# A change to a kernel

A Trainium2 kernel in raw Bass. Each change is traced through the code before it is run; then its result is given, and at the end why.

## The inputs

The reference program's inputs, by name, type and shape:

~~~text
L0_attn_hidden_states: float32 [16, 512, 256]
L0_attn_in_proj_w: float32 [1024, 256]
L0_attn_conv_w: float32 [512, 64, 4]
L0_attn_conv_b: float32 [512]
L0_attn_ln_g: float32 [512]
L0_attn_ln_b: float32 [512]
L0_attn_fc_w: float32 [256, 512]
L0_attn_fc_b: float32 [256]
L0_attn_cproj_w: float32 [512, 256]
L0_attn_cproj_b: float32 [512]
L0_attn_out_w: float32 [256, 512]
L0_ffn_wf: float32 [256, 256]
L0_ffn_uf: float32 [256, 256]
L0_ffn_bf: float32 [256]
L0_ffn_wi: float32 [256, 256]
L0_ffn_ui: float32 [256, 256]
L0_ffn_bi: float32 [256]
L0_ffn_wc: float32 [256, 256]
L0_ffn_uc: float32 [256, 256]
L0_ffn_bc: float32 [256]
L0_ffn_wo: float32 [256, 256]
L0_ffn_uo: float32 [256, 256]
L0_ffn_bo: float32 [256]
L0_ffn_in_c: float32 [256]
L0_c: float32 [16, 256]
L0_wmod: float32 [256, 1536]
L1_attn_w_qkv: float32 [256, 768]
L1_attn_w_out: float32 [256, 256]
L1_attn_head_scales: float32 [16]
L1_attn_head_dirs: float32 [16, 8]
L1_ffn_Wr: float32 [256, 8]
L1_ffn_br: float32 [8]
L1_ffn_W_up: float32 [4, 256, 682]
L1_ffn_b_up: float32 [4, 682]
L1_ffn_W_down: float32 [8, 682, 256]
L1_ffn_b_down: float32 [8, 256]
L1_c: float32 [16, 256]
L1_wmod: float32 [256, 1536]
~~~

## The kernel

This version passes the check below. Parts that the changes do not touch are left out, as marked.

~~~python
from contextlib import ExitStack
import numpy as np
import concourse.bass as bass
from concourse import mybir
F32 = mybir.dt.float32
F32R = mybir.dt.float32r
BF16 = mybir.dt.bfloat16
I32 = mybir.dt.int32
U32 = mybir.dt.uint32
ALU = mybir.AluOpType
ACT = mybir.ActivationFunctionType
AX = mybir.AxisListType
P = 128
NB = 16
T = 512
TT = T // P
D = 256
DK = D // P
NT = NB * TT
INNER = 512
IK = INNER // P
# ... lines 22 to 24 left out
SHIFT_A, SCALE_A, GATE_A, SHIFT_B, SCALE_B, GATE_B = 0, 2, 4, 6, 8, 10
class Signal:
    def __init__(self, ctx, nc, name, per=1, before=0):
        self.sem = ctx.enter_context(nc.semaphore(name))
        self.per, self.before = per, before
    def __call__(self, i, k):
        return self.sem, i * self.per + (self.before + k)
# ... lines 32 to 35 left out
def program(nc, t, out):
    with ExitStack() as outer:
        def keep(name, shape, dt=F32):
            return outer.enter_context(nc.sbuf_tensor(name, shape, dt))
        ps = outer.enter_context(nc.psum_tensor("psum", [P, 8, BANK], F32))
        mem = {
            "x": keep("x_residual", [P, NT, D]),
            "ident": keep("ident", [P, P]),
            "mod0": keep("mod0", [P, 12, NB]),
            "mod1": keep("mod1", [P, 12, NB]),
            "neg_half": keep("neg_half", [P, TT]),
# ... lines 47 to 62 left out
        def sb(name, shape, dt=F32):
            return ctx.enter_context(nc.sbuf_tensor(name, shape, dt))
        def sem(name):
            return ctx.enter_context(nc.semaphore(name))
# ... lines 67 to 70 left out
        mod = [mem["mod0"], mem["mod1"]]
        loaded, consts, silu_done, mod_done, raw, signed = (
            sem(n) for n in ("md_loaded", "md_consts", "md_silu", "md_product", "md_raw", "md_signed"))
        block = ctx.enter_context(nc.Block())
        @block.sync
        def _(sp):
            for l in range(2):
                sp.dma_start(cT[l][:, :, :], t[f"L{l}_cT"].rearrange("(k p) b -> p k b", p=P)).then_inc(loaded, 16)
                sp.dma_start(wmod[l][:, :, :], t[f"L{l}_wmod"].rearrange("(k p) n -> p k n", p=P)).then_inc(loaded, 16)
            sp.dma_start(mem["ident"][:, :], t["ident"]).then_inc(loaded, 16)
            sp.wait_ge(loaded, 5 * 16)
        @block.scalar
        def _(act):
            act.wait_ge(loaded, 5 * 16)
            for l in range(2):
                act.activation(silu_c[l][:, :, :], cT[l][:, :, :], ACT.Silu).then_inc(silu_done, 1)
        @block.tensor
        def _(pe):
            for l in range(2):
                pe.wait_ge(silu_done, l + 1)
                for j in range(12):
                    for k in range(DK):
                        last = pe.matmul(ps[:, l, j * NB:(j + 1) * NB], wmod[l][:, k, j * P:(j + 1) * P],
                                         silu_c[l][:, k, :], start=(k == 0), stop=(k == DK - 1))
                last.then_inc(mod_done, 1)
# ... lines 96 to 120 left out
        def sb(name, shape, dt=F32):
            return ctx.enter_context(nc.sbuf_tensor("mw_" + name, shape, dt))
        def sem(name):
            return ctx.enter_context(nc.semaphore("mw_" + name))
# ... lines 125 to 135 left out
        x_in, big, small = sem("x"), sem("big"), sem("small")
        scaled, consts, folded, hi, comb = (sem(n) for n in ("scaled", "consts", "folded", "hi", "comb"))
        block = ctx.enter_context(nc.Block())
# ... lines 139 to 209 left out
    x, ident, mod = mem["x"], mem["ident"], mem["mod0"]
    with ExitStack() as ctx:
        def sb(name, shape, dt=F32):
            return ctx.enter_context(nc.sbuf_tensor(name, shape, dt))
        def pair(name, shape):
            return sb(name + "_hi", shape, F32R), sb(name + "_lo", shape, F32R)
        def signal(name, per=1, before=0):
            return Signal(ctx, nc, "mx_" + name, per, before)
# ... lines 218 to 226 left out
        ones = sb("ones", [P, P], F32R)
# ... lines 228 to 233 left out
        var_eps = sb("var_eps", [P, TT])
        rstd = sb("rstd", [P, TT])
# ... lines 236 to 239 left out
        gate = sb("gate", [P, IK, T])
# ... lines 241 to 254 left out
        s_stat, s_mom, s_eps = signal("stat", TT), signal("moments", TT), signal("eps")
        s_pow, s_xn = signal("rstd"), signal("xn", TT)
        lnt, hTf, hTh, hTl = signal("ln_turned"), signal("hT_full", DK), signal("hT_hi", DK), signal("hT_lo", DK)
        hp, hh, hl = signal("h_product", IK), signal("h_hi", IK), signal("h_lo", IK)
        gp, gs = signal("gate_product", IK), signal("gate_silu", IK)
# ... lines 260 to 265 left out
        block = ctx.enter_context(nc.Block())
# ... lines 267 to 353 left out
        def _(pe):
            pe_turn_ln(pe, 0)
            pe_h(pe, 0, True)
            body(pe, 0, True, False)
            with pe.Fori(1, NB - 1) as i:
                body(pe, i, False, False)
            body(pe, NB - 1, False, True)
            pe_turn_out(pe, NB - 1)
# ... lines 362 to 454 left out
            pool.tensor_tensor(rstd[:, :], var_eps[:, :], mem["neg_half"][:, :], ALU.pow).then_inc(s_pow.sem, 1)
# ... lines 456 to 463 left out
        def _(pool):
            pool_rstd(pool, 0)
            with pool.Fori(0, NB - 1) as i:
                pool_body(pool, i, False)
            pool_body(pool, NB - 1, True)
# ... lines 469 to 522 left out
        def _(act):
            act_hT(act, 0, True)
            act_h_hi(act, 0, True)
            act_body(act, 0, True, False)
            with act.Fori(1, NB - 1) as i:
                act_body(act, i, False, False)
            act_body(act, NB - 1, False, True)
def recurrent_stage(nc, t, ps, mem):
    x, ident, mod = mem["x"], mem["ident"], mem["mod0"]
    STEPS = NB
    with ExitStack() as ctx:
        def sb(name, shape, dt=F32):
            return ctx.enter_context(nc.sbuf_tensor("rc_" + name, shape, dt))
        def pair(name, shape):
            return sb(name + "_hi", shape, F32R), sb(name + "_lo", shape, F32R)
        def signal(name, per=1, before=0):
            return Signal(ctx, nc, "rc_" + name, per, before)
# ... lines 540 to 545 left out
        def signal(name, per=1, before=0):
            return Signal(ctx, nc, "rc_" + name, per, before)
        with ExitStack() as ctx_w:
# ... lines 549 to 551 left out
            small, hi, lo, start = (ctx_w.enter_context(nc.semaphore("rcw_" + n)) for n in ("small", "hi", "lo", "start"))
            with nc.Block() as block:
                @block.sync
                def _(sp):
                    for n, name in enumerate(names):
                        if n >= len(full):
                            sp.wait_ge(lo, n - len(full) + 1)
                        sp.dma_start(full[n % len(full)][:, :, :],
                                     t[name + "T"].rearrange("(k p) n -> p k n", p=P)).then_inc(loaded[n], 16)
                        if n == 0:
                            for j, b in enumerate(("bf", "bi", "bc", "bo")):
                                sp.dma_start(bias[:, j, :], t[b]).then_inc(small, 16)
                            sp.dma_start(in_c[:, :], t["in_c"]).then_inc(small, 16)
                    sp.wait_ge(small, 5 * 16)
                @block.scalar
                def _(act):
                    for n, name in enumerate(names):
                        act.wait_ge(loaded[n], 16)
                        act.activation(w[name][0][:, :, :], full[n % len(full)][:, :, :], ACT.Copy).then_inc(hi, 1)
                @block.vector
                def _(dve):
                    dve.wait_ge(small, 5 * 16)
                    dve.tensor_copy(c[:, :, :], in_c[:, :].unsqueeze(2).to_broadcast([P, DK, T])).then_inc(start, 1)
                    for n, name in enumerate(names):
                        dve.wait_ge(hi, n + 1)
                        dve.tensor_tensor(w[name][1][:, :, :], full[n % len(full)][:, :, :],
                                          w[name][0][:, :, :].bitcast(F32), ALU.subtract).then_inc(lo, 1)
                    dve.wait_ge(start, 1)
                    dve.wait_ge(lo, len(names))
        with ExitStack() as ctx:
# ... lines 582 to 594 left out
            s_pow, s_xn = sig("rstd"), sig("xn", TT)
            lnt, hTf, hTh, hTl = sig("ln_turned"), sig("hT_full", DK), sig("hT_hi", DK), sig("hT_lo", DK)
            up, ga = sig("gate_product", 3 * DK), sig("gate", 3 * DK)
# ... lines 598 to 695 left out
            def _(dve):
                dve_layer_norm(dve, 0, True)
                dve_c_lo(dve, -1)
                dve_hT_lo(dve, 0)
                dve_layer_norm(dve, 1, False)
                with dve.Fori(0, STEPS - 2) as i:
                    dve_step(dve, i, False)
                    dve_layer_norm(dve, i + 2, False)
                dve_step(dve, STEPS - 2, False)
                dve_step(dve, STEPS - 1, True)
            def pool_rstd(pool, i):
                pool.wait_ge(*s_eps(i, 1))
                pool.tensor_tensor(rstd[:, :], var_eps[:, :], mem["neg_half"][:, :], ALU.pow).then_inc(s_pow.sem, 1)
# ... lines 709 to 714 left out
            def _(pool):
                pool_rstd(pool, 0)
                pool_rstd(pool, 1)
                with pool.Fori(0, STEPS - 2) as i:
                    pool_new(pool, i)
                    pool_rstd(pool, i + 2)
                pool_new(pool, STEPS - 2)
                pool_new(pool, STEPS - 1)
            def act_hT(act, i):
                act.wait_ge(*lnt(i, 1))
                act.nop(nofuse=True)
                for f in range(DK):
                    act.activation(hT[:, f, :], bank(SIDE + f), ACT.Identity,
                                   bias=mod[:, SHIFT_B + f, bass.ds(i, 1)],
                                   scale=mod[:, SCALE_B + f, bass.ds(i, 1)]).then_inc(hTf.sem, 1)
# ... lines 730 to 756 left out
            def _(act):
                act_c_hi(act, -1)
                act_hT(act, 0)
                act_out(act, 0)
                with act.Fori(0, STEPS - 1) as i:
                    act_step(act, i, False)
                act_step(act, STEPS - 1, True)
                act.wait_ge(*cop(0, 1))
                act.activation(out_c[:, :, :], ps[:, SIDE:SIDE + 2, :], ACT.Copy).then_inc(coe.sem, 1)
                act.wait_ge(*coe(0, 1))
        with ExitStack() as ctx:
            z = [sb2(ctx, nc, f"rt_z{n}", [P, DK, T]) for n in range(2)]
            d = [sb2(ctx, nc, f"rt_d{n}", [P, DK, T]) for n in range(2)]
            zs, th, sc, tu, ad = (Signal(ctx, nc, "rt_" + n, 2) for n in ("sum", "tanh", "gated", "turned", "added"))
# ... lines 771 to 790 left out
            def _(act):
                def step(i, u, first):
# ... lines 793 to 798 left out
                    for m in range(DK):
                        last = act.activation(d[u][:, m, :], d[u][:, m, :], ACT.Copy,
                                              scale=mod[:, GATE_B + m, bass.ds(2 * i + u, 1)])
# ... lines 802 to 824 left out
            def _(dve):
                with dve.Fori(0, NB // 2) as i:
                    for u in range(2):
                        dve.wait_ge(*tu(i, u + 1))
                        tiles = x[:, bass.ds((2 * i + u) * TT, TT), :]
                        dve.tensor_tensor(tiles, tiles, ps[:, 2 * u:2 * u + 2, :].rearrange(
                            "p k (a d) -> p (k a) d", a=2), ALU.add).then_inc(ad.sem, 1)
                dve.wait_ge(*ad(NB // 2 - 1, 2))
def sb2(ctx, nc, name, shape, dt=F32):
    return ctx.enter_context(nc.sbuf_tensor(name, shape, dt))
# ... lines 835 to 837 left out
NG = HEADS // GROUP
# ... lines 839 to 842 left out
LOADS = ((0, (0, 3), slice(0, 1)), (0, (3, 5), slice(1, 2)), (0, (5, 6), slice(2, 3)),
         (1, (0, 3), slice(0, 3)), (1, (3, 5), slice(0, 2)), (1, (5, 6), slice(0, 1)))
N_STORES = 2 * 3 * 2
STACK = len(Q_PARTS) * HD
def attention_weights(nc, t, ps, mem, wq, wk, wv, wo, ident_b, mask_q, mask_k):
    with ExitStack() as ctx:
        def sb(name, shape, dt=F32):
            return ctx.enter_context(nc.sbuf_tensor("aw_" + name, shape, dt))
        def sem(name):
            return ctx.enter_context(nc.semaphore("aw_" + name))
# ... lines 853 to 857 left out
        small, big, fold, prod, hi, lo, const = (sem(n) for n in ("small", "big", "fold", "prod", "hi", "lo", "const"))
        block = ctx.enter_context(nc.Block())
        @block.sync
        def _(sp):
            sp.dma_start(dirs[:, :], t["head_dirs"]).then_inc(small, 16)
            sp.dma_start(scales[:, :], t["head_scales"]).then_inc(small, 16)
            sp.dma_start(f_qT[:, :, :], t["wqT"].rearrange("(k p) n -> p k n", p=P)).then_inc(small, 16)
            for n, f in enumerate((f_k, f_v)):
                sp.dma_start(f[:, :, :], t["w_qkv"][:, (n + 1) * D:(n + 2) * D].rearrange(
                    "(k p) n -> p k n", p=P)).then_inc(big, 16)
            sp.dma_start(f_o[:, :, :], t["w_out1"].rearrange("(k p) n -> p k n", p=P)).then_inc(big, 16)
            sp.dma_start(masks[:, :, :], t["masks"].rearrange("n p m -> p n m")).then_inc(big, 16)
# ... lines 870 to 878 left out
                dve.scalar_tensor_tensor(d, mem["ident"][:, :], ATT_SCALE, d, ALU.mult, ALU.add).then_inc(fold, 1)
# ... lines 880 to 882 left out
            dve.tensor_copy(ident_b[:, :], mem["ident"][:, :]).then_inc(const, 1)
# ... lines 884 to 891 left out
        def _(act):
            for n, (f, w) in enumerate(((f_q, wq), (f_k, wk), (f_v, wv), (f_o, wo))):
                if n == 0:
                    act.wait_ge(fold, 5)
                if n == 1:
                    act.wait_ge(big, 64)
                act.activation(w[0][:, :, :], f[:, :, :], ACT.Copy).then_inc(hi, 1)
# ... lines 899 to 911 left out
def attention_stage(nc, t, ps, mem):
    x, ident, mod = mem["x"], mem["ident"], mem["mod1"]
    with ExitStack() as ctx:
        def sb(name, shape, dt=F32):
            return ctx.enter_context(nc.sbuf_tensor("at_" + name, shape, dt))
        def pair(name, shape):
            return sb(name + "_hi", shape, F32R), sb(name + "_lo", shape, F32R)
        def signal(name, per=1, before=0):
            return Signal(ctx, nc, "at_" + name, per, before)
# ... lines 921 to 929 left out
        var_eps, rstd = sb("var_eps", [P, TT]), sb("rstd", [P, TT])
# ... lines 931 to 952 left out
        s_stat, s_mom, s_eps = signal("stat", TT), signal("moments", TT), signal("eps")
        s_pow, s_xn = signal("rstd"), signal("xn", TT)
# ... lines 955 to 957 left out
        stored = signal("stored", 16 * N_STORES)
        loaded = [signal(f"loaded{g}", 16 * len(LOADS)) for g in range(NG)]
# ... lines 960 to 965 left out
        block = ctx.enter_context(nc.Block())
# ... lines 967 to 1163 left out
        def dve_norm(dve, b, first=False):
# ... lines 1165 to 1184 left out
        def dve_neg_max(dve, b, g, first=False):
# ... lines 1186 to 1303 left out
        def act_hT(act, b):
# ... lines 1305 to 1308 left out
            for f in range(DK):
                act.activation(hT[:, f, :], bank((SIDE_A, SIDE_B)[f]), ACT.Identity,
                               bias=mod[:, SHIFT_A + f, bass.ds(b, 1)],
                               scale=mod[:, SCALE_A + f, bass.ds(b, 1)]).then_inc(hTf.sem, 1)
# ... lines 1313 to 1327 left out
        def act_delta(act, b, m):
            act.wait_ge(*wp(b, m + 1))
            act.nop(nofuse=True)
            act.activation(delta[:, m, :], bank((SIDE_A, SIDE_B)[m]), ACT.Copy,
                           scale=mod[:, GATE_A + m, bass.ds(b, 1)]).then_inc(dl.sem, 1)
# ... lines 1333 to 1369 left out
            pool.tensor_tensor(rstd[:, :], var_eps[:, :], mem["neg_half"][:, :], ALU.pow).then_inc(s_pow.sem, 1)
# ... lines 1371 to 1376 left out
        def _(pool):
            pool_rstd(pool, 0)
            pool_rstd(pool, 1)
            pool_qk3(pool, 0)
            with pool.Fori(0, NB - 2) as i:
                pool_qk3(pool, i + 1)
                pool_rstd(pool, i + 2)
            pool_qk3(pool, NB - 1)
        def sp_store(sp, b, side):
            if side == 0 and not (isinstance(b, int) and b == 0):
                sp.wait_ge(*loaded[NG - 1](b - 1, loaded[0].per))
            sp.wait_ge(*q3(b, 2 * side + 2))
            for j in range(3):
                for m in range(2):
                    sp.dma_start(parts_dram[side, j, :, 8 * m:8 * m + 8, :].rearrange("c h t -> h c t"),
                                 qk_parts[side][:, j, m, :]).then_inc(stored.sem, 16)
        def sp_load(sp, b, g):
            if not (isinstance(b, int) and b == 0):
                sp.wait_ge(*stp(b - 1, 3 * GROUP * (g + 1)))
            if g == 0:
                sp.wait_ge(*stored(b, stored.per))
            for side, n, parts in LOADS:
# ... lines 1399 to 1401 left out
                sp.dma_start((q_stack, k_stack)[side][n[0] * HD:n[1] * HD, GROUP * g:GROUP * (g + 1), :], src
                             ).then_inc(loaded[g].sem, 16)
# ... lines 1404 to 1423 left out
        def _(sp):
            sp_store(sp, 0, 0)
            sp_store(sp, 0, 1)
            sp.wait_ge(const.sem, 4)
            for g in range(NG):
                sp_load(sp, 0, g)
            sp_row(sp, 0, 0)
            with sp.Fori(0, NB - 1) as i:
                sp_batch(sp, i, False)
            sp_batch(sp, NB - 1, True)
EXPERTS = 8
CAP = NB * T // EXPERTS
SLOTS = CAP // P
CHUNKS = CAP // T
FF = 682
FK = -(-FF // P)
PER_GROUP = 2
# ... lines 1441 to 1448 stand in the diff
            return ctx.enter_context(nc.sbuf_tensor("ro_" + name, shape, dt))
# ... lines 1450 to 1490 stand in the diff
                last.then_inc(lnt.sem, 1)
            def route(b, u, first):
                pe.wait_ge(*hTf(b, 1))
                for n in range(TT):
                    for k in range(DK):
# ... lines 1496 to 1501 stand in the diff
                    for f in range(DK):
                        last = pe.transpose(ps[:, 4 * u + 2 + n // 2, (n % 2) * D + f * P:(n % 2) * D + (f + 1) * P],
# ... lines 1504 to 1509 stand in the diff
            turn(2, 0, False)
            route(1, 1, True)
            with pe.Fori(1, NB // 2 - 1) as i:
# ... lines 1513 to 1520 left out
        def _(dve):
            def statistics(b, u):
# ... lines 1523 to 1530 left out
                dve.tensor_scalar(var_eps[u][:, :], moments[u][:, :, 1], EPS, None, ALU.add).then_inc(s_eps.sem, 1)
            def norm(b, u, first):
                if not first:
                    dve.wait_ge(*lnt(b - 2, 1))
                dve.wait_ge(*s_pow(b, 1))
                for n in range(TT):
                    tile = x[:, bass.ds(b * TT + n, 1), :].rearrange("p a d -> p (a d)")
                    dve.tensor_scalar(xn[u][:, n, :], tile, moments[u][:, n, 0:1], rstd[u][:, n:n + 1],
                                      ALU.subtract, ALU.mult).then_inc(s_xn.sem, 1)
            def keep_logits(b, u):
                dve.wait_ge(*lgp(b, 1))
# ... lines 1542 to 1548 stand in the diff
            norm(0, 0, True)
            dve.wait_ge(*s_xn(0, TT))
            statistics(2, 0)
            norm(1, 1, True)
            with dve.Fori(0, NB // 2 - 2) as i:
# ... lines 1554 to 1564 left out
                keep_logits(b + u, u)
            for u in range(2):
                keep_logits(b + 2 + u, u)
# ... lines 1568 to 1578 stand in the diff
                act.wait_ge(*lnt(b, 1))
                if not first:
                    act.wait_ge(*bp(b - 2, 1))
                act.nop(nofuse=True)
                for f in range(DK):
                    last = act.activation(hT[u][:, f, :], ps[:, 4 * u + f, :], ACT.Identity,
                                          bias=mod[:, SHIFT_B + f, bass.ds(b, 1)],
# ... lines 1586 to 1594 stand in the diff
            modulate(1, 1, True)
            keep_h(0, 0, True)
            modulate(2, 0, False)
            keep_h(0, 1, True)
            with act.Fori(1, NB // 2 - 1) as i:
                modulate(2 * i + 1, 1, False)
                keep_h(i, 0, False)
                modulate(2 * i + 2, 0, False)
                keep_h(i, 1, False)
# ... lines 1604 to 1610 stand in the diff
            return ctx.enter_context(nc.sbuf_tensor("ch_" + name, shape, dt))
        def sem(name):
            return ctx.enter_context(nc.semaphore("ch_" + name))
        top, total = sb("top", [P, NT]), sb("total", [P, NT])
        prob = sb("prob", [P, NT, EXPERTS])
        by_expert = sb("by_expert", [P, TT, EXPERTS, SEQ])
# ... lines 1617 to 1619 left out
        same, before = sb("same", [P, P]), sb("before", [P, P])
# ... lines 1621 to 1623 left out
        ones = sb("ones", [P, T])
# ... lines 1625 to 1632 left out
        low_b = sb("low_b", [P, TT, EXPERTS, SEQ], BF16)
        p_col = sb("p_col", [P, 1])
        tile_no = sb("tile_no", [P, TT, SEQ])
        one_hot = sb("one_hot", [P, SEQ * EXPERTS * SLOTS])
        facts = sb("facts", [P, TT, SEQ, EXPERTS, 2, SLOTS], BF16)
        match = [sb(f"match{j}", [P, EXPERTS, P], BF16) for j in range(TT)]
        number = sb("number", [P, EXPERTS, SLOTS])
        consts, s, e1, turned, cnt, counted, made, took, done = (sem(n) for n in (
# ... lines 1641 to 1647 stand in the diff
        steps = {}
        @block.sync
        def _(sp):
            for dst, name in ((bits_i, "bits_i"), (bits_f, "bits_f"), (same, "same_expert"), (before, "before"),
# ... lines 1652 to 1663 stand in the diff
            act.activation(prob[:, :, :], prob[:, :, :], ACT.Exp).then_inc(e1, 1)
        @block.vector
        def _(dve):
# ... lines 1667 to 1671 left out
            then(dve.tensor_reduce(top[:, :], logits[:, :, :], AX.X, ALU.max))
            then(dve.tensor_tensor(prob[:, :, :], logits[:, :, :], top[:, :].unsqueeze(2).to_broadcast([P, NT, EXPERTS]),
# ... lines 1674 to 1687 left out
            dve.wait_ge(consts, 16 * n_consts)
# ... lines 1689 to 1692 left out
            with dve.Fori(0, BITS) as i:
                if True:
# ... lines 1695 to 1700 left out
                    dve.tensor_scalar(step[:, :], ps[:, 1, 0:1], float(CAP), bits_f[:, bass.ds(i, 1)], ALU.is_ge,
                                      ALU.mult).then_inc(s, 1)
# ... lines 1703 to 1757 left out
        def _(pe):
# ... lines 1759 to 1763 left out
            pe.wait_ge(consts, 16 * n_consts)
# ... lines 1765 to 1767 left out
            pe.wait_ge(s, steps["counts"])
            pe.matmul(ps[:, 2, 0:1], same[:, :], counts[:, 0:1], start=True, stop=True)
            pe.matmul(ps[:, 3, 0:1], before[:, :], counts[:, 1:2], start=True, stop=True).then_inc(turned, 1)
            pe.wait_ge(s, steps["upto"])
            pe.matmul(ps[:, 4, 0:1], before[:, :], upto[:, T - 1:T], start=True, stop=True).then_inc(turned, 1)
            pe.wait_ge(s, steps["place"])
# ... lines 1774 to 1776 left out
            pe.wait_ge(s, steps["facts"])
            def add_up(c, first, final):
                for j in range(TT):
                    pe.wait_ge(m_sems[j], c + 1)
                    for e in range(EXPERTS):
                        w = 2 * SLOTS
                        rhs = facts[:, j, bass.ds(c, 1), e, :, :].rearrange("p c v a -> p (c v a)")
                        last = pe.matmul(ps[:, 6, e * w:(e + 1) * w], match[j][:, e, :], rhs,
                                         start=(first and j == 0 and e == 0), stop=(final and j == TT - 1),
                                         skip_group_check=True)
                    last.then_inc(u_sems[j], 1)
                if final:
                    pe.wait_ge(u_sems[TT - 1], SEQ)
            add_up(0, True, False)
            with pe.Fori(1, SEQ - 1) as c:
# ... lines 1792 to 1798 stand in the diff
        def sb(name, shape, dt=F32):
            return ctx.enter_context(nc.sbuf_tensor("ex_" + name, shape, dt))
        def pair(name, shape):
            return sb(name + "_hi", shape, F32R), sb(name + "_lo", shape, F32R)
        def signal(name, per=1, before=0):
            return Signal(ctx, nc, "ex_" + name, per, before)
        f_up = sb("f_up", [P, DK, FK * P])
        f_down = [sb(f"f_down{e}", [P, FK, D]) for e in range(PER_GROUP)]
        w_up = pair("w_up", [P, DK, FK * P])
        w_down = [pair(f"w_down{e}", [P, FK, D]) for e in range(PER_GROUP)]
        b_up = sb("b_up", [P, GROUPS, FK])
        b_down = sb("b_down", [P, EXPERTS, D])
        tok = [sb(f"tok{u}", [P, TT, ROW]) for u in range(2)]
        tok_s = pair("tok", [P, DK, T])
        mid = [sb(f"mid{n}", [P, T]) for n in range(3)]
        mid_s = pair("mid", [P, FK, T])
        summed = sb("summed", [P, TT, D])
        result = [sb(f"result{u}", [P, TT, D]) for u in range(2)]
        small = signal("small")
        up_in, dn_in = signal("up_loaded", 16), [signal(f"down_loaded{e}", 16) for e in range(PER_GROUP)]
# ... lines 1819 to 1825 stand in the diff
        def up_bank(f):
            return ps[:, 2 + f % 3, :]
        @block.gpsimd
        def _(pool):
            def gather(n, e, c, u, first):
                if not first:
                    pool.wait_ge(*rs(n - 2, TT))
                    pool.nop(nofuse=True)
                for a in range(TT):
                    pool.indirect_dma_start(
                        out=tok[u][:, a, :], out_offset=None, in_=rows_dram[:, :],
                        in_offset=bass.IndirectOffsetOnAxis(ap=index[:, e, c * TT + a:c * TT + a + 1], axis=0)
                    ).then_inc(gath[u].sem, 16)
            def scatter(n, e, c, u, first):
                pool.wait_ge(*rs(n, TT))
                if not first:
                    pool.wait_ge(*scat(n - 1, 16 * TT))
# ... lines 1843 to 1849 stand in the diff
            gather(*order[0], True)
            gather(*order[1], True)
# ... lines 1852 to 1855 left out
            pool.wait_ge(*scat(len(order) - 1, 16 * TT))
        @block.sync
        def _(sp):
            sp.dma_start(b_up[:, :, :], t["b_up"]).then_inc(small.sem, 16)
            sp.dma_start(b_down[:, :, :], t["b_down"].partition_broadcast(P)).then_inc(small.sem, 16)
            def load(g, first):
                if not first:
                    sp.wait_ge(*ul(g - 1, 1))
                sp.dma_start(f_up[:, :, :], t["w_up"][bass.ds(g, 1), :, :].rearrange("g (k p) n -> p (g k) n", p=P)
                             ).then_inc(up_in.sem, 16)
                for e in range(PER_GROUP):
                    if not first:
                        sp.wait_ge(*dlo(g - 1, e + 1))
                    sp.dma_start(f_down[e][:, :, :], t["w_down"][bass.ds(g * PER_GROUP + e, 1), :, :].rearrange(
                        "g (k p) n -> p (g k) n", p=P)).then_inc(dn_in[e].sem, 16)
# ... lines 1871 to 1874 left out
        def _(pe):
            def turn(n, u, gathers, first):
                pe.wait_ge(gath[u].sem, gathers)
# ... lines 1878 to 1883 left out
            def inner(n, g, first):
                pe.wait_ge(*tl(n, DK))
                pe.wait_ge(*ul(g, 1))
                for f in range(FK):
                    if f >= 3:
                        pe.wait_ge(*si(n, f - 2))
                    elif not first:
                        pe.wait_ge(*si(n - 1, FK - 2 + f))
# ... lines 1892 to 1894 left out
                    last.then_inc(up.sem, 1)
            def outer(n, g, e, first):
                pe.wait_ge(*ml(n, FK))
                pe.wait_ge(*dlo(g, e + 1))
                for a in range(TT):
                    if a % 2 == 0 and not first:
                        pe.wait_ge(*sm(n - 1, a + 2))
# ... lines 1902 to 1905 left out
                    if a % 2:
                        last.then_inc(dp.sem, 1)
# ... lines 1908 to 1920 left out
        def _(dve):
# ... lines 1922 to 1924 left out
                                  ALU.subtract).then_inc(ul.sem, 1)
            def split_down(g, e):
# ... lines 1927 to 1932 stand in the diff
                    dve.tensor_tensor(tok_s[1][:, f, :], ps[:, f, :], tok_s[0][:, f, :].bitcast(F32),
                                      ALU.subtract).then_inc(tl.sem, 1)
            def group(g, first, final):
# ... lines 1936 to 1942 stand in the diff
                        tok_lo(n + 1)
                    for a in range(TT):
                        if a % 2 == 0:
                            dve.wait_ge(*dp(n, a // 2 + 1))
                        if a == 0 and not (first and m == 0):
                            dve.wait_ge(*rs(n - 1, TT))
# ... lines 1949 to 1954 stand in the diff
                    if not final and m == CHUNKS - 1:
                        split_down(g + 1, 0)
            dve.wait_ge(small.sem, 32)
# ... lines 1958 to 1962 left out
            with dve.Fori(1, GROUPS - 1) as g:
# ... lines 1964 to 1966 left out
        def _(act):
            def split_up(g):
                act.wait_ge(*up_in(g, 16))
                act.activation(w_up[0][:, :, :], f_up[:, :, :], ACT.Copy).then_inc(uh.sem, 1)
            def split_down(g, e):
                act.wait_ge(*dn_in[e](g, 16))
                act.activation(w_down[e][0][:, :, :], f_down[e][:, :, :], ACT.Copy).then_inc(dh.sem, 1)
            def tok_hi(n):
                for f in range(DK):
                    act.wait_ge(*tp(n, f + 1))
                    act.activation(tok_s[0][:, f, :], ps[:, f, :], ACT.Copy).then_inc(th.sem, 1)
            def group(g, first, final):
                for m in range(PER_LOOP):
                    n, e = g * PER_LOOP + m, m // CHUNKS
                    for f in range(FK):
                        act.wait_ge(*up(n, f + 1))
                        if f >= 3:
                            act.wait_ge(*ml(n, f - 2))
                        elif not (first and m == 0):
                            act.wait_ge(*ml(n - 1, FK - 2 + f))
                        act.nop(nofuse=True)
                        act.activation(mid[f % 3][:, :], up_bank(f), ACT.Silu,
                                       bias=b_up[:, bass.ds(g, 1), f:f + 1].rearrange("p g f -> p (g f)")
# ... lines 1990 to 2015 stand in the diff
            tok_hi(0)
            group(0, True, False)
# ... lines 2018 to 2115 stand in the diff
        return np.asarray(i[name]).reshape(-1, P).T
    conv_w = np.asarray(i["L0_attn_conv_w"])
    g = conv_w.shape[1]
    blocks = np.zeros((IK * TAPS, P, P), np.float32)
# ... lines 2120 to 2139 left out
    before = same & (row < col_no)
    a = {
# ... lines 2142 to 2153 left out
        "before": before.astype(np.float32), "iota": np.tile(np.arange(P, dtype=np.float32), (P, 1)),
# ... lines 2155 to 2170 left out
~~~

## The check

Each version is built for the chip and then run in the instruction-level simulator with its race detector on. The run must end, and the outputs must be finite and agree with the reference within bounds. A version can fail by a data race, a semaphore race, a deadlock, NaN or inf, wrong values, a read of memory that it has not written, or a refusal by the build. The simulator fills memory that was never written with NaN and refuses most reads of bytes that still belong to an earlier tile. The race detector takes semaphore waits and drains, with what follows from them, as order. Queue order serves between TensorE's matmuls and transposes, except in the row-tile case below; on another engine it does not order a compute instruction's write after an earlier compute instruction's read, whatever the distance. It also counts as data races, when nothing orders them, two engines on one PSUM bank and 32-partition quadrant, reads included; two matmuls from different row tiles of one tiling mode into one bank and quadrant; and two Pool instructions in which different Q7 cores both read or both write the same 16 partitions, the cores being counted from each operand's start partition. A wait on an engine's compute instruction covers its earlier compute instructions. Most reads of SBUF or PSUM bytes last written under another tensor's name are refused, padding included.

## Change 1, to the kernel above

~~~diff
--- before.py
+++ after.py
@@ -1441,8 +1441,8 @@
 GROUPS = EXPERTS // PER_GROUP
 SEQ = NB * T // 512
 BITS = 30
-ROW = D + EXPERTS
-def router_stage(nc, t, ps, mem, rows_dram, y_dram, logits):
+ROW = D + EXPERTS + D
+def router_stage(nc, t, ps, mem, rows_dram, logits):
     x, ident, mod = mem["x"], mem["ident"], mem["mod1"]
     with ExitStack() as ctx:
         def sb(name, shape, dt=F32):
@@ -1450,41 +1450,43 @@
         def signal(name, per=1, before=0):
             return Signal(ctx, nc, "ro_" + name, per, before)
         w_r, b_r = sb("w_r", [P, DK, EXPERTS]), sb("b_r", [P, EXPERTS])
-        zeros = sb("zeros", [P, 8 * D])
+        ones = sb("ones", [P, P])
+        diag = [sb(f"diag{u}", [P, DK, P]) for u in range(2)]
+        gate_row = [sb(f"gate_row{u}", [P, D]) for u in range(2)]
         stats, moments, var_eps, rstd, xn = ([sb(f"{n}{u}", [P, TT] + tail) for u in range(2)] for n, tail in (
             ("stats", [6]), ("moments", [2]), ("var_eps", []), ("rstd", []), ("xn", [D])))
         hT = [sb(f"hT{u}", [P, DK, T]) for u in range(2)]
         h_tok = [sb(f"h_tok{u}", [P, TT, D]) for u in range(2)]
-        small, zeroed, cleared = signal("small"), signal("zeroed"), signal("cleared")
+        small, filled = signal("small"), signal("ones")
         s_stat, s_mom, s_eps = signal("stat", TT), signal("moments", TT), signal("eps")
         s_pow, s_xn = signal("rstd"), signal("xn", TT)
         lnt, hTf, lgp, lgs, bp, be = (signal(n) for n in (
             "ln_turned", "hT", "logit_product", "logits", "turned_back", "h_kept"))
-        stored = [signal(f"stored{u}", 16) for u in range(2)]
+        dg, gp, gk = (signal(n) for n in ("diag", "gate_product", "gate_kept"))
+        stored = [signal(f"stored{u}", 32) for u in range(2)]
         block = ctx.enter_context(nc.Block())
         @block.sync
         def _(sp):
             sp.dma_start(w_r[:, :, :], t["w_r"].rearrange("(k p) n -> p k n", p=P)).then_inc(small.sem, 16)
             sp.dma_start(b_r[:, :], t["b_r"].partition_broadcast(P)).then_inc(small.sem, 16)
-            sp.wait_ge(zeroed.sem, 1)
-            for n in range(8):
-                sp.dma_start(y_dram[n * 8 * P:(n + 1) * 8 * P, :].rearrange("(p a) d -> p (a d)", p=P),
-                             zeros[:, :]).then_inc(cleared.sem, 16)
             with sp.Fori(0, NB // 2) as i:
                 for u in range(2):
                     b = 2 * i + u
                     sp.wait_ge(*be(b, 1))
                     sp.dma_start(rows_dram[bass.ds(b * T, T), 0:D].rearrange("(n p) d -> p n d", p=P),
                                  h_tok[u][:, :, :]).then_inc(stored[u].sem, 16)
+                    sp.wait_ge(*gk(b, 1))
+                    sp.dma_start(rows_dram[bass.ds(b * T, T), D + EXPERTS:ROW].rearrange("(n p) d -> p n d", p=P),
+                                 gate_row[u][:, :].unsqueeze(1).to_broadcast([P, TT, D])).then_inc(stored[u].sem, 16)
             for u in range(2):
-                sp.wait_ge(stored[u].sem, 16 * (NB // 2))
-            sp.wait_ge(cleared.sem, 8 * 16)
+                sp.wait_ge(*stored[u](NB // 2 - 1, 32))
         @block.tensor
         def _(pe):
             def turn(b, u, first):
                 pe.wait_ge(*s_xn(b, TT))
                 if not first:
                     pe.wait_ge(*lgs(b - 2, 1))
+                    pe.wait_ge(*gk(b - 2, 1))
                 for f in range(DK):
                     for n in range(TT):
                         last = pe.transpose(ps[:, 4 * u + f, n * P:(n + 1) * P], xn[u][:, n, f * P:(f + 1) * P], ident[:, :])
@@ -1496,6 +1498,11 @@
                         last = pe.matmul(ps[:, 4 * u, n * EXPERTS:(n + 1) * EXPERTS], hT[u][:, k, n * P:(n + 1) * P],
                                          w_r[:, k, :], start=(k == 0), stop=(k == DK - 1))
                 last.then_inc(lgp.sem, 1)
+                pe.wait_ge(*dg(b, 1))
+                for f in range(DK):
+                    last = pe.matmul(ps[:, 4 * u + 1, f * P:(f + 1) * P], ones[:, :], diag[u][:, f, :],
+                                     start=True, stop=True)
+                last.then_inc(gp.sem, 1)
                 if not first:
                     pe.wait_ge(*be(b - 2, 1))
                 for n in range(TT):
@@ -1504,6 +1511,7 @@
                                             hT[u][:, f, n * P:(n + 1) * P], ident[:, :])
                 last.then_inc(bp.sem, 1)
             pe.wait_ge(small.sem, 32)
+            pe.wait_ge(filled.sem, 1)
             turn(0, 0, True)
             turn(1, 1, True)
             route(0, 0, True)
@@ -1542,7 +1550,6 @@
                 dve.tensor_tensor(logits[:, bass.ds(b * TT, TT), :],
                                   ps[:, 4 * u, 0:TT * EXPERTS].rearrange("p (n e) -> p n e", e=EXPERTS),
                                   b_r[:, :].unsqueeze(1).to_broadcast([P, TT, EXPERTS]), ALU.add).then_inc(lgs.sem, 1)
-            dve.memset(zeros[:, :], 0.0).then_inc(zeroed.sem, 1)
             dve.wait_ge(small.sem, 32)
             statistics(0, 0)
             statistics(1, 1)
@@ -1568,11 +1575,23 @@
             dve.wait_ge(*lgs(NB - 1, 1))
         @block.gpsimd
         def _(pool):
-            with pool.Fori(0, NB // 2) as i:
+            def steps(b, u, first):
+                pool.wait_ge(*s_eps(b, 1))
+                pool.tensor_tensor(rstd[u][:, :], var_eps[u][:, :], mem["neg_half"][:, :], ALU.pow
+                                   ).then_inc(s_pow.sem, 1)
+                if not first:
+                    pool.wait_ge(*gp(b - 2, 1))
+                pool.nop(nofuse=True)
+                for f in range(DK):
+                    last = pool.tensor_tensor(diag[u][:, f, :], ident[:, :],
+                                              mod[:, GATE_B + f, bass.ds(b, 1)].to_broadcast([P, P]), ALU.mult)
+                last.then_inc(dg.sem, 1)
+            pool.memset(ones[:, :], 1.0).then_inc(filled.sem, 1)
+            for u in range(2):
+                steps(u, u, True)
+            with pool.Fori(1, NB // 2) as i:
                 for u in range(2):
-                    pool.wait_ge(*s_eps(2 * i + u, 1))
-                    pool.tensor_tensor(rstd[u][:, :], var_eps[u][:, :], mem["neg_half"][:, :], ALU.pow
-                                       ).then_inc(s_pow.sem, 1)
+                    steps(2 * i + u, u, False)
         @block.scalar
         def _(act):
             def modulate(b, u, first):
@@ -1586,9 +1605,11 @@
                                           scale=mod[:, SCALE_B + f, bass.ds(b, 1)])
                 last.then_inc(hTf.sem, 1)
             def keep_h(i, u, first):
+                act.wait_ge(*gp(2 * i + u, 1))
+                if not first:
+                    act.wait_ge(*stored[u](i - 1, 32))
+                act.activation(gate_row[u][:, :], ps[:, 4 * u + 1, 0:D], ACT.Copy).then_inc(gk.sem, 1)
                 act.wait_ge(*bp(2 * i + u, 1))
-                if not first:
-                    act.wait_ge(*stored[u](i - 1, 16))
                 act.activation(h_tok[u][:, :, :].rearrange("p n d -> p (n d)"),
                                ps[:, 4 * u + 2:4 * u + 4, :].rearrange("p k n -> p (k n)"), ACT.Copy).then_inc(be.sem, 1)
             modulate(0, 0, True)
@@ -1604,7 +1625,7 @@
             modulate(NB - 1, 1, False)
             keep_h(NB // 2 - 1, 0, False)
             keep_h(NB // 2 - 1, 1, False)
-def choose_stage(nc, t, ps, mem, rows_dram, logits, index):
+def choose_stage(nc, t, ps, mem, rows_dram, logits, index, out):
     ident = mem["ident"]
     with ExitStack() as ctx:
         def sb(name, shape, dt=F32):
@@ -1641,7 +1662,7 @@
             "consts", "steps", "exp", "turned", "count", "counted", "made", "took", "done"))
         m_sems = [sem(f"match{j}") for j in range(TT)]
         u_sems = [sem(f"used{j}") for j in range(TT)]
-        stored = sem("stored")
+        stored, sums = sem("stored"), sem("sums_started")
         tested = sem("tested")
         block = ctx.enter_context(nc.Block())
         n_consts = 7
@@ -1652,12 +1673,14 @@
                               (iota_f, "iota"), (p_col, "p_col")):
                 sp.dma_start(dst[:, :], t[name]).then_inc(consts, 16)
             sp.dma_start(tile_no[:, :, :], t["tile_no"]).then_inc(consts, 16)
+            sp.dma_start(out.rearrange("b (n p) d -> p (b n) d", p=P), mem["x"][:, :, :]).then_inc(sums, 16)
             sp.wait_ge(s, 6)
             with nc.allow_non_contiguous_dma(reason="eight probabilities a row"):
                 for n in range(4):
-                    sp.dma_start(rows_dram[n * 2048:(n + 1) * 2048, D:ROW].rearrange("(n p) e -> p n e", p=P),
+                    sp.dma_start(rows_dram[n * 2048:(n + 1) * 2048, D:D + EXPERTS].rearrange("(n p) e -> p n e", p=P),
                                  prob[:, n * 16:(n + 1) * 16, :]).then_inc(stored, 16)
             sp.wait_ge(stored, 64)
+            sp.wait_ge(sums, 16)
         @block.scalar
         def _(act):
             act.wait_ge(s, 2)
@@ -1792,7 +1815,8 @@
                 add_up(c, False, False)
             add_up(SEQ - 1, False, True)
             pe.drain().then_inc(done, 1)
-def expert_stage(nc, t, ps, mem, rows_dram, y_dram, index):
+def expert_stage(nc, t, ps, mem, rows_dram, index, out):
+    rows_out = out.rearrange("b t d -> (b t) d")
     ident = mem["ident"]
     PER_LOOP = PER_GROUP * CHUNKS
     with ExitStack() as ctx:
@@ -1819,7 +1843,8 @@
         uh, ul, dh, dlo = signal("up_hi"), signal("up_lo"), signal("down_hi", PER_GROUP), signal("down_lo", PER_GROUP)
         gath = [signal(f"gathered{u}", 16 * TT) for u in range(2)]
         tp, th, tl = signal("turned", DK), signal("tok_hi", DK), signal("tok_lo", DK)
-        up, si, mh, ml = (signal(n, FK) for n in ("up_product", "silu", "mid_hi", "mid_lo"))
+        up, si, ml = (signal(n, FK) for n in ("up_product", "silu", "mid_lo"))
+        mh, mh_dve = signal("mid_hi", FK // 2), signal("mid_hi_odd", FK // 2)
         dp, sm, rs = signal("down_product", 2), signal("summed", TT), signal("result", TT)
         scat = signal("scattered", 16 * TT)
         block = ctx.enter_context(nc.Block())
@@ -1843,7 +1868,7 @@
                 pool.nop(nofuse=True)
                 for a in range(TT):
                     pool.indirect_dma_start(
-                        out=y_dram[:, :], out_offset=bass.IndirectOffsetOnAxis(
+                        out=rows_out, out_offset=bass.IndirectOffsetOnAxis(
                             ap=index[:, e, c * TT + a:c * TT + a + 1], axis=0),
                         in_=result[u][:, a, :], in_offset=None, compute_op=ALU.add).then_inc(scat.sem, 16)
             order = [(n, n // CHUNKS, n % CHUNKS, n % 2) for n in range(EXPERTS * CHUNKS)]
@@ -1927,6 +1952,8 @@
                 dve.wait_ge(*dh(g, e + 1))
                 dve.tensor_tensor(w_down[e][1][:, :, :], f_down[e][:, :, :], w_down[e][0][:, :, :].bitcast(F32),
                                   ALU.subtract).then_inc(dlo.sem, 1)
+            def prob_ready(g, m):
+                return gath[m % 2].sem, (g * (PER_LOOP // 2) + m // 2 + 1) * (16 * TT)
             def tok_lo(n):
                 for f in range(DK):
                     dve.wait_ge(*th(n, f + 1))
@@ -1936,7 +1963,12 @@
                 for m in range(PER_LOOP):
                     n = g * PER_LOOP + m
                     for f in range(FK):
-                        dve.wait_ge(*mh(n, f + 1))
+                        if f % 2:
+                            dve.wait_ge(*si(n, f + 1))
+                            dve.tensor_copy(mid_s[0][:, f, :], mid[f % 3][:, :]).then_inc(mh_dve.sem, 1)
+                            dve.wait_ge(*mh_dve(n, f // 2 + 1))
+                        else:
+                            dve.wait_ge(*mh(n, f // 2 + 1))
                         dve.tensor_tensor(mid_s[1][:, f, :], mid[f % 3][:, :], mid_s[0][:, f, :].bitcast(F32),
                                           ALU.subtract).then_inc(ml.sem, 1)
                     if not (final and m == PER_LOOP - 1):
@@ -1949,6 +1981,16 @@
                         dve.tensor_tensor(summed[:, a, :], ps[:, 6 + a // 2, (a % 2) * D:(a % 2 + 1) * D],
                                           b_down[:, bass.ds(g * PER_GROUP + m // CHUNKS, 1), :].rearrange(
                                               "p e d -> p (e d)"), ALU.add).then_inc(sm.sem, 1)
+                    dve.wait_ge(*prob_ready(g, m))
+                    if not (first and m < 2):
+                        dve.wait_ge(*scat(n - 2, 16 * TT))
+                    for a in range(TT):
+                        dve.wait_ge(*sm(n, a + 1))
+                        dve.nop(nofuse=True)
+                        dve.scalar_tensor_tensor(result[m % 2][:, a, :], summed[:, a, :],
+                                                 tok[m % 2][:, a, bass.ds(g * PER_GROUP + (D + m // CHUNKS), 1)],
+                                                 tok[m % 2][:, a, D + EXPERTS:ROW], ALU.mult, ALU.mult
+                                                 ).then_inc(rs.sem, 1)
                     if not final and m == PER_LOOP - 1:
                         split_up(g + 1)
                         split_down(g + 1, 1)
@@ -1990,26 +2032,18 @@
                                        ).then_inc(si.sem, 1)
                         if f == 0 and not (first and m == 0):
                             act.wait_ge(*dp(n - 1, 2))
-                        act.wait_ge(*si(n, f + 1))
-                        act.activation(mid_s[0][:, f, :], mid[f % 3][:, :], ACT.Copy).then_inc(mh.sem, 1)
+                        if f % 2 == 0:
+                            act.wait_ge(*si(n, f + 1))
+                            act.activation(mid_s[0][:, f, :], mid[f % 3][:, :], ACT.Copy).then_inc(mh.sem, 1)
                     if not (final and m == PER_LOOP - 1):
                         tok_hi(n + 1)
-                    for a in range(TT):
-                        act.wait_ge(*sm(n, a + 1))
-                        if a == 0 and not (first and m < 2):
-                            act.wait_ge(*scat(n - 2, 16 * TT))
-                        if a == 0 and m == 0 and not first:
-                            act.wait_ge(*prob_ready(g, m))
-                        act.nop(nofuse=True)
-                        act.activation(result[m % 2][:, a, :], summed[:, a, :], ACT.Copy,
-                                       scale=tok[m % 2][:, a, bass.ds(g * PER_GROUP + (D + e), 1)]).then_inc(rs.sem, 1)
+                    if not final and m % CHUNKS == CHUNKS - 1:
+                        act.wait_ge(*dp(n, 2))
                     if not final and m == PER_LOOP - 1:
                         split_up(g + 1)
                         split_down(g + 1, 1)
                     if not final and m == CHUNKS - 1:
                         split_down(g + 1, 0)
-            def prob_ready(g, m):
-                return gath[m % 2].sem, (g * (PER_LOOP // 2) + m // 2 + 1) * (16 * TT)
             split_up(0)
             split_down(0, 0)
             split_down(0, 1)
@@ -2018,98 +2052,15 @@
             with act.Fori(1, GROUPS - 1) as g:
                 group(g, False, False)
             group(GROUPS - 1, False, True)
-def combine_stage(nc, t, ps, mem, y_dram, out):
-    x, ident, mod = mem["x"], mem["ident"], mem["mod1"]
-    with ExitStack() as ctx:
-        def sb(name, shape, dt=F32):
-            return ctx.enter_context(nc.sbuf_tensor("co_" + name, shape, dt))
-        def signal(name, per=1, before=0):
-            return Signal(ctx, nc, "co_" + name, per, before)
-        BUFS = 2
-        y = [sb(f"y{u}", [P, TT, D]) for u in range(BUFS)]
-        ones = sb("ones", [P, P])
-        diag = [sb(f"diag{u}", [P, DK, P]) for u in range(BUFS)]
-        consts = signal("consts")
-        loaded = [signal(f"loaded{u}", 16) for u in range(BUFS)]
-        dg, bc, sc, ad = (signal(n) for n in ("diag", "gate", "scaled", "added"))
-        stored = [signal(f"stored{u}", 16) for u in range(BUFS)]
-        block = ctx.enter_context(nc.Block())
-        @block.sync
-        def _(sp):
-            def load(b, i, u, first):
-                if not first:
-                    sp.wait_ge(*stored[u](i - 1, 16))
-                sp.dma_start(y[u][:, :, :], y_dram[bass.ds(b * T, T), :].rearrange("(n p) d -> p n d", p=P)
-                             ).then_inc(loaded[u].sem, 16)
-            load(0, 0, 0, True)
-            load(1, 0, 1, True)
-            with sp.Fori(1, NB // 2) as i:
-                for u in range(BUFS):
-                    load(2 * i + u, i, u, False)
-        @block.scalar
-        def _(act):
-            with act.Fori(0, NB // 2) as i:
-                for u in range(BUFS):
-                    b = 2 * i + u
-                    act.wait_ge(*ad(b, 1))
-                    act.dma_start(out[bass.ds(b, 1), :, :].rearrange("b (n p) d -> p (b n) d", p=P),
-                                  y[u][:, :, :]).then_inc(stored[u].sem, 16)
-            for u in range(BUFS):
-                act.wait_ge(stored[u].sem, 16 * (NB // BUFS))
-        @block.gpsimd
-        def _(pool):
-            pool.memset(ones[:, :], 1.0).then_inc(consts.sem, 1)
-            def make(b, u, first):
-                if not first:
-                    pool.wait_ge(*bc(b - 2, 1))
-                    pool.nop(nofuse=True)
-                for f in range(DK):
-                    last = pool.tensor_tensor(diag[u][:, f, :], ident[:, :],
-                                              mod[:, GATE_B + f, bass.ds(b, 1)].to_broadcast([P, P]), ALU.mult)
-                last.then_inc(dg.sem, 1)
-            make(0, 0, True)
-            make(1, 1, True)
-            with pool.Fori(1, NB // 2) as i:
-                for u in range(BUFS):
-                    make(2 * i + u, u, False)
-        @block.tensor
-        def _(pe):
-            def spread(b, u, first):
-                pe.wait_ge(*dg(b, 1))
-                if not first:
-                    pe.wait_ge(*sc(b - 2, 1))
-                for f in range(DK):
-                    last = pe.matmul(ps[:, u, f * P:(f + 1) * P], ones[:, :], diag[u][:, f, :], start=True, stop=True)
-                last.then_inc(bc.sem, 1)
-            pe.wait_ge(consts.sem, 1)
-            spread(0, 0, True)
-            spread(1, 1, True)
-            with pe.Fori(1, NB // 2) as i:
-                for u in range(BUFS):
-                    spread(2 * i + u, u, False)
-        @block.vector
-        def _(dve):
-            with dve.Fori(0, NB // 2) as i:
-                for u in range(BUFS):
-                    b = 2 * i + u
-                    dve.wait_ge(*loaded[u](i, 16))
-                    dve.wait_ge(*bc(b, 1))
-                    dve.tensor_tensor(y[u][:, :, :], y[u][:, :, :],
-                                      ps[:, u, 0:D].unsqueeze(1).to_broadcast([P, TT, D]), ALU.mult).then_inc(sc.sem, 1)
-                    dve.wait_ge(*sc(b, 1))
-                    dve.tensor_tensor(y[u][:, :, :], y[u][:, :, :], x[:, bass.ds(b * TT, TT), :], ALU.add
-                                      ).then_inc(ad.sem, 1)
 def moe_stage(nc, t, ps, mem, out):
     rows_dram = nc.dram_tensor("token_rows", (NB * T, ROW), F32, kind="Internal").ap()
-    y_dram = nc.dram_tensor("moe_sums", (NB * T, D), F32, kind="Internal").ap()
     with ExitStack() as ctx:
         index = ctx.enter_context(nc.sbuf_tensor("slot_tokens", [P, EXPERTS, SLOTS], I32))
         with ExitStack() as ctx_l:
             logits = ctx_l.enter_context(nc.sbuf_tensor("logits", [P, NT, EXPERTS], F32))
-            router_stage(nc, t, ps, mem, rows_dram, y_dram, logits)
-            choose_stage(nc, t, ps, mem, rows_dram, logits, index)
-        expert_stage(nc, t, ps, mem, rows_dram, y_dram, index)
-        combine_stage(nc, t, ps, mem, y_dram, out)
+            router_stage(nc, t, ps, mem, rows_dram, logits)
+            choose_stage(nc, t, ps, mem, rows_dram, logits, index, out)
+        expert_stage(nc, t, ps, mem, rows_dram, index, out)
 def _layout(i):
     c = np.ascontiguousarray
     def col(name):
~~~

### Trace

1. The hunks, in diff order.
 - `ROW` goes from 264 to 520; the `y_dram` argument leaves.
 - Router buffers: `zeros` leaves; `ones`, `diag[2]`, `gate_row[2]` and signals `filled`, `dg`, `gp`, `gk` come; `stored` has per 32.
 - Router SP: the clearing of `y_dram` leaves; a gate-row DMA to columns 264:520 comes.
 - Router PE: `turn` also waits on `gk(b-2)`; `route` makes the gate product in bank 4u+1; PE waits on `filled`.
 - Router DVE: the zero memset leaves. Pool: `steps` writes `rstd` and `diag`. ACT: `keep_h` copies the gate first.
 - Choose: `x` is stored into `out`, counted by `sums`; probabilities go to columns 256:264.
 - Expert: scatter targets `rows_out`; `mh` has per 3, and `mh_dve` is new; DVE makes the odd `mid_s[0]` slices and all of `result`; ACT gains `dp(n, 2)` waits.
 - `combine_stage` leaves.

2. Bank 4u+1 in the router. `turn(b)` writes it at f=1, ACT `modulate` reads it and raises `hTf`. `route(b)` begins with `pe.wait_ge(*hTf(b, 1))`, so the gate product comes after that read. ACT reads bank 4u+1 after `gp(b)`. Meanwhile PE may be transposing back into 4u+2 and 4u+3, and DVE may read logits in 4u: all different banks. The next writer, `turn(b+2)`, waits on `gk(b, 1)`. The two `start=True` products complete disjoint columns 0:128 and 128:256, so clearing the bits loses no open sum.

3. Could the new waits form a cycle? PE runs turn 0, turn 1, route 0, turn 2, route 1, then turn 3, route 2 and so on. `turn(2)` needs `gk(0)`, from `keep_h(0,0)` after `modulate(1,1)`, which needs only turn 1. Pool `steps(2)` raises `s_pow(2)` before waiting on `gp(0)`, which route 0 provides from `dg(0)`. `steps(3)` must pass `gp(0)` first, then `gp(1)` for its own diag; route 1 precedes turn 3. In general `s_pow(b)` depends on `gp(b-3)`, which is behind PE. For b=15, `gp(12)` precedes turn 15. No cycle.

4. Reuse of router buffers. `diag[u]` is rewritten after `gp(b-2)`, which comes after both matmuls. `rstd[u]` is rewritten after `s_eps(b)`; DVE issues `statistics(2, 0)` after `norm(0, 0, True)`, and a wait covers earlier DVE work. `ones` is written once by Pool and read after `filled`. `gate_row` and `h_tok` are rewritten after `stored[u](i - 1, 32)`, value 32i. Do partial counts of later DMAs satisfy it? The stores of trip i need `be`, which this same ACT stream raises only afterwards, so exactly 32i increments exist. The last wait is 7·32+32=256, against 8 trips of 32.

5. The gate values. `ones.T @ diag` gives gate[d] on every partition. The DMA source repeats it over four n with step 0; the Trainium skill's DMA page lets a source repeat, while a destination element must be named once, and it is. Columns 0:256, 256:264 and 264:520 fill the 520-column row for all 8192 rows before any gather.

6. The removed clearing and the base of the sums. Formerly zero-filled `y_dram` received the scatters. Now `out` receives `x` through `"b (n p) d -> p (b n) d"`; b stride 512·256 equals 4·128·256, so (b n) merges. SP waits on `sums` ≥ 16 before that block ends, and the scatters belong to the next stage. Nothing printed in choose writes `x`. The skill warns that an accumulate may lose another access's write in between; `scatter(n)` waits on `scat(n - 1)`, and the initial store has landed. Indices within a scatter are the same as before.

7. Arithmetic: formerly x + gate·sum(prob·y), now x + sum(prob·y·gate). These differ only by rounding. `rows_out` merges contiguous b and t and has shape [8192, 256], the old target's shape.

8. Space in the expert stage. `tok` goes from 8448 to 16640 bytes. Stage total: f_up 6144, f_down 12288, w_up 12288, w_down 24576, b_up 96, b_down 8192, tok 16640, tok_s 8192, mid 6144, mid_s 24576, summed 4096, result 8192 = 131424. Adding x 65536, ident 512, mod 1536, neg_half 16 and index 256 gives 199280. The skill gives about 208 KiB. That leaves about 13,500 bytes; the rest of `mem` is left out and not guessed.

9. Odd `mid_s[0]` slices. With FK=6, ACT makes f=0,2,4 with `mh` counts 1,2,3; DVE makes 1,3,5 with `mh_dve` 1,2,3. DVE waits on `si(n, f+1)` before reading `mid`, then on `mh_dve` before subtracting. The read-after-write wait is there. DVE may write an F32R output in SBUF, as its existing subtracts do.
 Does the DVE write overtake PE's reads of n-1? DVE already waited on `dp(n-1, 2)` at a=2, and PE's outer waited on `ml(n-1, FK)`, which also orders DVE's own earlier read. ACT's writes come after its `dp(n-1, 2)` wait at f=0.

10. `mid[f%3]` reuse. ACT at f=3 waits on `ml(n, 1)`, after the f=0 copy and subtract. At f=4 it waits on `ml(n, 2)`, which covers DVE's copy of f=1. At next n, f=0,1,2 wait for counts 4,5,6, covering f=3,4,5.

11. `result` on DVE. `summed` is read after `sm(n, a+1)`; its rewrite waits on `rs(n-1, TT)`, closing DVE's own write-after-read. `result[m%2]` waits on `scat(n-2, 64)` from n=2. Value for n=2 is 64, and scatter 1 waits on scatter 0's full count, so it cannot fill it. `tok` is read after `prob_ready`: g=0,m=0 gives 64; g=1,m=1 (n=5) gives 192; g=3,m=3 (n=15) gives 512. Gather n+2 needs `rs(n)`, so no later increment helps. The column D+2g+m//2 is right, and the operand order matches `scalar_tensor_tensor(d, ident, ATT_SCALE, d, ...)`. All inputs start at partition 0.

12. Waits lost from ACT. Its old `sm(n)` waits protected `w_down` and `w_up` from `split_*`. Now `dp(n, 2)` at m=1 and m=3 puts the splits after PE's outer of that expert; PE had waited on `ul` and `dlo`, so DVE's earlier reads are covered too. `tok_hi(n+1)` precedes this wait, so DVE's `tok_lo` can proceed. PE's outer needs `ml(n)`, already fed by the mid loop, and `sm(n-1)`, finished in DVE's previous trip. Gather n+1 needs `rs(n-1)`, also finished. PE's loop order is left out; nothing printed makes a cycle.

13. Weighing. No definite failure is found. The riskiest new access is DVE's write of odd `mid_s[0]` slices while PE may read the previous chunk; it is closed by DVE's `dve.wait_ge(*dp(n, a // 2 + 1))` in the preceding trip. Residual risks are the hidden part of SBUF and the hidden PE order. The forecast is a pass.

Verdict before the run: it passes the check (chance of passing: 85 in 100).

### Result

The version passed the check.

## Why change 1 passed

A near version failed with a data race:

~~~text
RaceCondition: Single-core race (core 0)
WRITE(ex_w_down0_hi) without proper synchronization with prior op READ(ex_w_down0_hi) which is PE instruction #12582, but this WRITE is only synchronized with PE instructions through #12579.
Prior Instruction I-8661 :  PE Matmult out=[dt.float32@psum_set+3072:[[4096, 128], [1, 256]]] in=[dt.float32r@ex_w_down0_hi_set:[[1536, 128], [1, 256]], dt.float32r@ex_mid_lo_set:[[3072, 128], [1, 128]]] start_tensor_calc=False stop_tensor_calc=False tile_size=(128, 128) tile_position=(0, 0) 
[cut]
~~~

From that version to this one:

~~~diff
--- before.py
+++ after.py
@@ -2038,4 +2038,6 @@
                     if not (final and m == PER_LOOP - 1):
                         tok_hi(n + 1)
+                    if not final and m % CHUNKS == CHUNKS - 1:
+                        act.wait_ge(*dp(n, 2))
                     if not final and m == PER_LOOP - 1:
                         split_up(g + 1)
~~~

The easiest place to break was ACT's overwrite of the down weights for the next group. In `group`, ACT used to run `act.wait_ge(*sm(n, a + 1))` for its `result` copies. `summed` is made from the down product, so those waits also put `split_down` after PE's outer matmuls of chunk n. The copies moved to DVE and took the waits with them. The waits on PE that remained on ACT were `up(n, f + 1)`, `dp(n - 1, 2)` at f == 0 and the `tp` waits in `tok_hi(n + 1)`, none of which names the outer product of n.

The line that restores the order is `act.wait_ge(*dp(n, 2))` under `m % CHUNKS == CHUNKS - 1`. With CHUNKS = 2 it runs at m = 1, before `split_down(g + 1, 0)`, and at m = 3, before `split_up` and `split_down(g + 1, 1)`.

The near version lacks exactly these two lines. Its message names a write of `ex_w_down0_hi` ordered only through PE #12579, against the read by #12582, a matmul that also takes `ex_mid_lo`, so one of `outer`. The writer is not printed; likely it is the Copy in `split_down(g + 1, 0)` at m = 1. The rule, that a write needs a wait covering the earlier read on another engine, comes from the check and the message.

On a chip. No chip run of this version is shown, and a pass in the simulator leaves that open.

The trace in hindsight. The forecast was right. Step 12 decided it: it listed the `sm(n)` waits that left ACT and found `dp(n, 2)` at m = 1 and m = 3 in their place. Step 13 put the top risk at the odd `mid_s[0]` slices, while the near run broke at the weights step 12 had closed. Recounted and correct: 131424 and 199280 bytes in step 8; 32i and 256 in step 4; 64, 192 and 512 in step 11. Two doubts rested on left-out lines: the rest of `mem` in step 8 and PE's loop order in step 12. The pass settles both for the check: the build found space and the run ended.

To carry over. When work moves from one engine to another, list the waits that leave with it, and for each buffer the old engine still overwrites, find a remaining or added wait that covers the last read by the third engine.
